# A change to a kernel

A Trainium2 kernel in Tile for eight cores. Each change is traced through the code before it is run; then its result is given, and at the end why.

## The inputs

From the reference program:

~~~python
kernel_name = 'mk_metaformer_d1_conv_nchw128_661d36'
_drawn_inputs = setup_float32
def setup_float32(seed: int = 0):
    np.random.seed(seed)
    _w = jnp.asarray
    def _rec_inputs():
        import jax
        import jax.numpy as jnp
        _gk = jax.random.key(0)
        x = 7.22e-05 + 1 * jax.random.normal(jax.random.fold_in(_gk, 1), (16, 128, 64, 64), jnp.float32)
        return x
    x = _rec_inputs()
    def _L0_conv_setup():
        import jax, jax.numpy as jnp
        import numpy as np
        from jax import lax
        DN = ('NCHW', 'OIHW', 'NCHW')
        key = jax.random.key(0)
        k1, k2, k3 = jax.random.split(key, 3)
        B, C, H, W = (16, 128, 64, 64)
        hid, ker = (128, 3)
        x = jax.random.normal(k1, (B, C, H, W), dtype=jnp.float32)
        W_is = jax.random.normal(k2, (4 * hid, C, 1, ker), dtype=jnp.float32) * 0.02
        b_is = jnp.zeros((4 * hid,), dtype=jnp.float32)
        W_ss = jax.random.normal(k3, (4 * hid, hid, 1, ker), dtype=jnp.float32) * 0.02
        b_ss = jnp.zeros((4 * hid,), dtype=jnp.float32)
        return {'x': x, 'W_is': W_is, 'b_is': b_is, 'W_ss': W_ss, 'b_ss': b_ss}
    _L0_conv_all = _L0_conv_setup()
    _L0_conv_in = {k: v for k, v in _L0_conv_all.items() if k in ('W_is', 'b_is', 'W_ss', 'b_ss', )}
    del _L0_conv_all
    def _L0_ffn_setup():
        import jax, jax.numpy as jnp
        import numpy as np
        BN_EPS = 1e-05
        key = jax.random.key(0)
        k1, k2, k3 = jax.random.split(key, 3)
        B, T, I, H = (64, 2048, 128, 128)
        x = jax.random.normal(k1, (B, T, I), dtype=jnp.float32)
        W = jax.random.normal(k2, (H, I), dtype=jnp.float32) * (1.0 / np.sqrt(I))
        V = jnp.linalg.qr(jax.random.normal(k3, (H, H), dtype=jnp.float32))[0]
        gamma = jnp.ones((H,), dtype=jnp.float32)
        beta = jnp.zeros((H,), dtype=jnp.float32)
        return {'x': x, 'W': W, 'V': V, 'gamma': gamma, 'beta': beta}
    _L0_ffn_all = _L0_ffn_setup()
    _L0_ffn_in = {k: v for k, v in _L0_ffn_all.items() if k in ('W', 'V', 'gamma', 'beta', )}
    del _L0_ffn_all
    return {
        "x": x,
        "L0_conv_W_is": _L0_conv_in["W_is"],
        "L0_conv_b_is": _L0_conv_in["b_is"],
        "L0_conv_W_ss": _L0_conv_in["W_ss"],
        "L0_conv_b_ss": _L0_conv_in["b_ss"],
        "L0_ffn_W": _L0_ffn_in["W"],
        "L0_ffn_V": _L0_ffn_in["V"],
        "L0_ffn_gamma": _L0_ffn_in["gamma"],
        "L0_ffn_beta": _L0_ffn_in["beta"],
    }
def setup_float32(seed=0):
    import zlib
    import numpy as np
    out = dict(_drawn_inputs(seed))
    spreads = {'L0_conv_b_is': (0.0, 0.1),
     'L0_conv_b_ss': (0.0, 0.1),
     'L0_ffn_gamma': (1.0, 0.551),
     'L0_ffn_beta': (0.0, 0.41)}
    factors = {'L0_conv_W_ss': 4.143}
    for name, (base, spread) in spreads.items():
        noise = np.random.default_rng([zlib.crc32(name.encode()), seed]).standard_normal(out[name].shape)
        drawn = base * np.exp(spread * noise) if base else spread * noise
        out[name] = jnp.asarray(drawn.astype(out[name].dtype))
    for name, factor in factors.items():
        out[name] = (out[name] * factor).astype(out[name].dtype)
    return out
def setup_inputs():
    return {k: jnp.asarray(v).astype(jnp.bfloat16) for k, v in setup_float32(0).items()}
~~~

## The kernel

This version passes the check below.

~~~python
import concourse.bass as bass
from concourse import mybir
from concourse.libnrt import PhysicalAddress, get_dma_mask_from_physical, logical_to_physical_core_id
from concourse.masks import make_identity
BF = mybir.dt.bfloat16
F32 = mybir.dt.float32
ALU = mybir.AluOpType
ACTF = mybir.ActivationFunctionType
ET = mybir.EngineType
NB = 2
HR, WC = 64, 64
NT = HR * WC
HP = 68
XP = 66
WARM = 6
RHO2 = 1.1
L = 8
SC = 128
STREAMS = [(0, 0, 2), (0, 256, 2), (0, 512, 4), (0, 1024, 4), (0, 1536, 4)]
STREAMS += [(b, t0, L) for b in range(NB) for t0 in range(0, NT, 1024) if b or t0 >= 2048]
PIECES = [(b, t0, SC * step) for b, t0, step in STREAMS]
def input_shard_spec():
    return {"x": (("core_a", "core_b", "hbm"), None, None, None)}
def kernel(tc, ins, outs):
    nc = tc.nc
    x_d = ins["x"].rearrange("b c h w -> c b (h w)")
    out_d = outs[0].rearrange("b c h w -> b c (h w)")
    out_c = outs[0].rearrange("b c h w -> c b (h w)")
    with (
        tc.sbuf_pool(name="const", bufs=1) as cp,
        tc.sbuf_pool(name="big", bufs=1) as bp,
        tc.sbuf_pool(name="work", bufs=2) as wp,
        tc.psum_pool(name="ps", bufs=1) as pp,
        tc.tile_pool(name="dram", bufs=2, space=bass.MemoryType.DRAM) as dp,
    ):
        X = bp.tile([128, NB, NT], BF, name="X")
        XY = bp.tile([128, NB, HR, XP], BF, name="XY")
        H = bp.tile([128, NB, HR, HP], BF, name="H")
        TH = bp.tile([128, NB, NT + WARM], BF, name="TH")
        GA = bp.tile([128, 7, NB * NT], BF, name="GA")
        Yv = XY[:].rearrange("p b h w -> p (b h w)")
        wis = GA[:, 0, 0:1536].rearrange("p (g c k) -> p g c k", g=4, k=3)
        wss = GA[:, 0, 1536:3072].rearrange("p (g c k) -> p g c k", g=4, k=3)
        wis_d = ins["L0_conv_W_is"].rearrange("(g o) c u k -> o g (c u) k", g=4)
        wss_d = ins["L0_conv_W_ss"].rearrange("(g o) c u k -> o g (c u) k", g=4)
        wT = cp.tile([128, 4, 5, 128], BF, name="wT")
        wv = cp.tile([128, 2, 128], BF, name="wv")
        gb = cp.tile([128, 2], BF, name="gb")
        nc.scalar.dma_start(out=wis, in_=wis_d)
        nc.sync.dma_start(out=X[:, :, 0:256], in_=x_d[:, :, 0:256])
        for k, name in ((1, "L0_conv_b_is"), (0, "L0_conv_b_ss")):
            nc.sync.dma_start(out=wT[127:128, :, k, :], in_=ins[name].rearrange("(u g o) -> u g o", u=1, g=4))
        nc.sync.dma_start(out=X[:, :, 256:512], in_=x_d[:, :, 256:512])
        nc.sync.dma_start(out=wss, in_=wss_d)
        ones = cp.tile([1, 512], BF, name="ones")
        nc.vector.memset(ones[:, 0:65], 1.0)
        nc.vector.memset(XY[:, :, :, 0:2], 0.0)
        nc.sync.dma_start(out=XY[127:128].rearrange("p b h w -> p (b h) w")[:, :, 1:66],
                          in_=ones[:, 0:65].rearrange("p (a w) -> p a w", a=1).to_broadcast([1, NB * HR, 65]))
        nc.sync.dma_start(out=X[:, :, 512:1536], in_=x_d[:, :, 512:1536])
        nc.sync.dma_start(out=X[:, :, 1536:4096], in_=x_d[:, :, 1536:4096])
        nc.sync.dma_start(out=wv[:, 0, :], in_=ins["L0_ffn_W"][:, :])
        nc.sync.dma_start(out=wv[:, 1, :], in_=ins["L0_ffn_V"][:, :])
        nc.sync.dma_start(out=gb[:, 0:1], in_=ins["L0_ffn_gamma"].rearrange("(o u) -> o u", u=1))
        nc.sync.dma_start(out=gb[:, 1:2], in_=ins["L0_ffn_beta"].rearrange("(o u) -> o u", u=1))
        warm = cp.tile([128, 1], F32, name="warm")
        nc.vector.memset(warm[:], 0.0)
        nc.scalar.activation(warm[:], warm[:], ACTF.Sigmoid)
        ident = cp.tile([128, 128], BF, name="ident")
        make_identity(nc, ident[:])
        onec = cp.tile([128, 1], BF, name="onec")
        nc.vector.memset(onec[:], 1.0 / 128)
        mhalf = cp.tile([128, 8], F32, name="mhalf")
        nc.vector.memset(mhalf[:], -0.5)
        zeros = cp.tile([128, 512], BF, name="zeros")
        nc.vector.memset(zeros[:], 0.0)
        nc.vector.memset(ones[:, 65:], 1.0)
        cen = cp.tile([128, 128], BF, name="cen")
        nc.vector.tensor_scalar(out=cen[:], in0=ident[:], scalar1=1.0 / 128, scalar2=None, op0=ALU.subtract)
        nident = cp.tile([128, 128], BF, name="nident")
        nc.vector.tensor_scalar(out=nident[:], in0=ident[:], scalar1=-1.0, scalar2=None, op0=ALU.mult)
        nc.gpsimd.memset(H[:, :, :, 0:2], 0.0)
        nc.gpsimd.memset(H[:, :, :, 66:68], 0.0)
        for b in range(NB):
            nc.sync.dma_start(out=TH[127:128, b, WARM:].rearrange("p (a w) -> p a w", w=512),
                              in_=ones[:].rearrange("p (a w) -> p a w", a=1).to_broadcast([1, 8, 512]))
        def bank(tag, shape, dt=F32):
            return pp.tile(shape, dt, name=tag)
        def spin(n, tag):
            t = bank(tag, [128, 512])
            for _ in range(n):
                nc.tensor.matmul(t[:], zeros[:, 0:128], zeros[:], start=True, stop=True)
        def prep_is(q):
            pt = bank(f"g{q}", [128, 2, 2, 128])
            for j in range(2):
                g = 2 * q + j
                for k in range(2):
                    nc.tensor.matmul(pt[:, j, k], wis[:, g, :, k], ident[:], start=(j == 0 and k == 0), stop=False)
                    nc.tensor.matmul(pt[:, j, k], wis[:, g, 127:128, k].to_broadcast([128, 128]), nident[:],
                                     start=False, stop=(j == 1 and k == 1))
            (nc.scalar.copy if q else nc.vector.tensor_copy)(wT[0:127, 2 * q:2 * q + 2, 0:2], pt[0:127])
        def prep_ss(q):
            pt = bank("ED"[q], [128, 2, 3, 128], BF)
            for j in range(2):
                for k in range(3):
                    nc.tensor.transpose(pt[:, j, k, :], wss[:, 2 * q + j, :, k], ident[:])
            return pt
        def copy_ss(eng, pt, g, n):
            (nc.scalar.copy if eng == "act" else nc.vector.tensor_copy)(wT[:, g:g + n, 2:5], pt[:, g % 2:g % 2 + n])
        class Fast:
            def __init__(self, src, dst, eps, dtag, vtag, rtag):
                self.src, self.dst, self.eps, self.tags = src, dst, eps, (dtag, vtag, rtag)
            def rows(self, t):
                return t[0:127].rearrange("p (a w) -> p a w", w=self.dst.shape[-1]) if len(self.dst.shape) == 3 else t[0:127]
            def centre(self):
                self.d = bank(self.tags[0], [128, 256])
                nc.tensor.matmul(self.d[:], cen[:], self.src, start=True, stop=True)
            def square(self):
                self.sq = wp.tile([128, 256], BF, name="sq")
                nc.scalar.activation(self.sq[:], self.d[:], ACTF.Square)
            def copy(self, eng=None):
                (eng or nc.scalar.copy)(self.dst, self.rows(self.d[:]))
            def var(self):
                self.v = bank(self.tags[1], [128, 2])
                for j in range(2):
                    nc.tensor.matmul(self.v[:, j:j + 1], self.sq[:, j * 128:(j + 1) * 128], onec[:], start=True, stop=True)
            def rstd(self):
                ve = wp.tile([128, 2], F32, name="vef")
                self.r = wp.tile([128, 2], BF, name="rf")
                nc.vector.tensor_scalar(out=ve[:], in0=self.v[:], scalar1=self.eps, scalar2=None, op0=ALU.add)
                nc.gpsimd.tensor_tensor(out=self.r[:], in0=ve[:], in1=mhalf[:, 0:2], op=ALU.pow)
            def spread(self):
                self.rb = bank(self.tags[2], [128, 256])
                for j in range(2):
                    nc.tensor.matmul(self.rb[:, j * 128:(j + 1) * 128], self.r[:, j:j + 1].to_broadcast([128, 128]),
                                     ident[:], start=True, stop=True)
            def scale(self):
                nc.vector.tensor_tensor(out=self.dst, in0=self.dst, in1=self.rows(self.rb[:]), op=ALU.mult)
        def xcols(b, r0, nr):
            return X[:, b, r0 * 64:(r0 + nr) * 64]
        def thcols(b, r0, nr):
            return TH[:, b, WARM + r0 * 64:WARM + (r0 + nr) * 64]
        bns = cp.tile([128, 32, 6], F32, name="bns")
        nbn = [0]
        def tok_add(b, r0, nr):
            blk = xcols(b, r0, nr).rearrange("p (a w) -> p a w", w=64)
            nc.gpsimd.tensor_tensor(out=blk, in0=blk, in1=H[:, b, r0:r0 + nr, 2:66], op=ALU.add)
        from collections import defaultdict
        jobs = defaultdict(list)
        def at(step, slot, fn):
            jobs[(step, slot)].append(fn)
        def run(step, slot):
            for fn in jobs.pop((step, slot), []):
                fn()
        def plan_unit(st, kind, s, q, b, r0):
            box = {}
            def f_cen():
                box["d"] = bank("D", [128, 256])
                nc.tensor.matmul(box["d"][:], cen[:], xcols(b, r0, 4), start=True, stop=True)
            def f_sq():
                box["sq"] = wp.tile([128, 256], BF, name="sq")
                nc.scalar.activation(box["sq"][:], box["d"][:], ACTF.Square)
            def f_cp(lo, hi):
                if kind == "x":
                    dst = XY[0:127, b, r0 + lo:r0 + hi, 2:66]
                    src = box["d"][0:127].rearrange("p (a w) -> p a w", w=64)[:, lo:hi]
                else:
                    dst = thcols(b, r0 + lo, hi - lo)[0:127]
                    src = box["d"][0:127, lo * 64:hi * 64]
                nc.scalar.copy(dst, src)
            def f_v():
                box["v"] = bank("E", [128, 2])
                for j in range(2):
                    nc.tensor.matmul(box["v"][:, j:j + 1], box["sq"][:, j * 128:(j + 1) * 128], onec[:],
                                     start=True, stop=True)
            def f_eps():
                if q == 0:
                    st["ve"] = wp.tile([128, 8], F32, name="ve")
                nc.vector.tensor_scalar(out=st["ve"][:, 2 * q:2 * q + 2], in0=box["v"][:],
                                        scalar1=1e-6 if kind == "x" else 1e-5, scalar2=None, op0=ALU.add)
            at(s, "pe1", f_cen)
            at(s, "act2", f_sq)
            at(s, "act3", lambda: f_cp(0, 1))
            at(s + 1, "act1", lambda: f_cp(1, 4))
            at(s + 1, "pe0", f_v)
            at(s + 1, "dve1", f_eps)
        def plan_single(kind, s, b, r0, rb_step, wx_step=None):
            st = {}
            plan_unit(st, kind, s, 0, b, r0)
            def f_pow():
                st["r"] = wp.tile([128, 2], BF, name="r2")
                nc.gpsimd.tensor_tensor(out=st["r"][:], in0=st["ve"][:, 0:2], in1=mhalf[:, 0:2], op=ALU.pow)
            def f_rb(tag="E"):
                st["rp"] = bank(tag, [128, 256])
                for j in range(2):
                    nc.tensor.matmul(st["rp"][:, j * 128:(j + 1) * 128], st["r"][:, j:j + 1].to_broadcast([128, 128]),
                                     ident[:], start=True, stop=True)
            def f_mul():
                if kind == "x":
                    blk = XY[0:127, b, r0:r0 + 4, 2:66]
                    rr = st["rp"][0:127, :].rearrange("p (a w) -> p a w", w=64)
                else:
                    blk = thcols(b, r0, 4)[0:127]
                    rr = st["rp"][0:127, :]
                nc.vector.tensor_tensor(out=blk, in0=blk, in1=rr, op=ALU.mult)
            at(s + 1, "pool", f_pow)
            if rb_step is not None:
                at(rb_step, "pe2", f_rb)
                at(rb_step, "dve2", f_mul)
            if wx_step is not None:
                plan_wx(wx_step, b, r0)
            return f_rb, f_mul
        rpad = {kind: cp.tile([128, 128], BF, name=f"rpad{kind}") for kind in "xt"}
        for t in rpad.values():
            nc.gpsimd.memset(t[:], 0.0)
        def plan_batch(kind, s, units):
            st = {}
            for q, (b, r0) in enumerate(units):
                plan_unit(st, kind, s + q, q, b, r0)
            n = 2 * len(units)
            def f_pow():
                nc.gpsimd.tensor_tensor(out=rpad[kind][:, 0:n], in0=st["ve"][:, 0:n], in1=mhalf[:, 0:n], op=ALU.pow)
            def f_rt():
                st["rt"] = bank("E", [128, 128])
                nc.tensor.matmul(st["rt"][:], rpad[kind][:], ident[:], start=True, stop=True)
            def f_rc():
                st["rs"] = wp.tile([8, 128], BF, name="rs")
                nc.vector.tensor_copy(out=st["rs"][0:n, :], in_=st["rt"][0:n, :])
                st["rd"] = dp.tile([8, 128], BF, name="rd")
                nc.sync.dma_start(out=st["rd"][0:n, :], in_=st["rs"][0:n, :])
                st["rb"] = wp.tile([128, 1024], BF, name="rb")
                nc.sync.dma_start(out=st["rb"][:, 0:n * 128],
                                  in_=st["rd"][0:n, :].rearrange("q t -> (q t)").partition_broadcast(128))
            def f_mul(q, b, r0):
                if kind == "x":
                    blk = XY[0:127, b, r0:r0 + 4, 2:66]
                    rr = st["rb"][0:127, q * 256:(q + 1) * 256].rearrange("p (a w) -> p a w", w=64)
                else:
                    blk = thcols(b, r0, 4)[0:127]
                    rr = st["rb"][0:127, q * 256:(q + 1) * 256]
                nc.gpsimd.tensor_tensor(out=blk, in0=blk, in1=rr, op=ALU.mult)
            e = s + len(units)
            at(e, "pool", f_pow)
            late = 1 if kind == "t" else 0
            at(e + 2 + late, "pe2", f_rt)
            at(e + 2 + late, "dve2", f_rc)
            for q, (b, r0) in enumerate(units):
                at(e + 4 + late + (2 if kind == "t" and units[0][1] == 40 else 1) * (q // 2), "pool", lambda q=q, b=b, r0=r0: f_mul(q, b, r0))
            return e + 7
        def make_wx(b, r0):
            box = {}
            def f_wx(tag="E"):
                box["w"] = bank(tag, [128, 256])
                nc.tensor.matmul(box["w"][:], wvT[:, 0, :], thcols(b, r0, 4), start=True, stop=True)
            def f_bn():
                nc.vector.bn_stats(out=bns[:, nbn[0], :], in_=box["w"][:])
                nbn[0] += 1
            return f_wx, f_bn
        def plan_wx(s, b, r0):
            f_wx, f_bn = make_wx(b, r0)
            at(s, "pe2", f_wx)
            at(s, "dve2", f_bn)
        cst = [None] * NB
        live = [dict() for _ in range(NB)]
        gates = [dict() for _ in range(NB)]
        shared = {}
        def lstm_is(b, s, which):
            for n in which:
                if n in (1, 2):
                    if b == 0:
                        shared[n] = bank(("a0", "a1")[n - 1], [128, NB, 64])
                    gates[b][n] = shared[n][:, b]
                else:
                    gates[b][n] = bank(f"{'o' if n == 0 else 'g'}{b}", [128, 64])[:]
                ap = gates[b][n]
                mm = nc.tensor.matmul(ap, wT[:, n, 1, :], XY[:, b, s, 2:66], start=True, stop=False)
                nc.tensor.matmul(ap, wT[:, n, 0, :], XY[:, b, s, 1:65], start=False, stop=(s == 0))
                if n in (1, 2) and b:
                    tc.add_manual_dep(mm.ins, live[0][n].ins.name,
                                      mybir.DependencyInfo(mybir.DependencyClass.Sync, mybir.DependencyReason.DATA),
                                      reason="one engine at a time in a PSUM bank")
        def lstm_ss(b, s, which):
            if s == 0:
                return
            for n in which:
                for k in range(3):
                    nc.tensor.matmul(gates[b][n], wT[:, n, 2 + k, :], H[:, b, s - 1, 1 + k:65 + k],
                                     start=False, stop=(k == 2))
        def act_ifg(b, s):
            m = live[b]
            for key, n, fn in (("f", 1, ACTF.Sigmoid), ("i", 0, ACTF.Sigmoid), ("g", 3, ACTF.Tanh)):
                if n == 1 and s == 0:
                    continue
                m[key] = wp.tile([128, 64], BF, name=f"{key}g{b}")
                m[n] = nc.scalar.activation(m[key][:], gates[b][n], fn)
        def act_o(b):
            m = live[b]
            m["oo"] = wp.tile([128, 64], BF, name=f"oo{b}")
            m[2] = nc.scalar.activation(m["oo"][:], gates[b][2], ACTF.Sigmoid)
        def dve_fc(b, s):
            m = live[b]
            if s:
                m["fc"] = wp.tile([128, 64], F32, name=f"fc{b}")
                nc.vector.tensor_tensor(out=m["fc"][:], in0=m["f"][:], in1=cst[b][:], op=ALU.mult)
        def dve_ig(b):
            m = live[b]
            m["ig"] = wp.tile([128, 64], BF, name=f"ig{b}")
            nc.vector.tensor_tensor(out=m["ig"][:], in0=m["i"][:], in1=m["g"][:], op=ALU.mult)
        def dve_add(b, s):
            m = live[b]
            c = wp.tile([128, 64], F32, name=f"c{b}")
            if s:
                nc.vector.tensor_tensor(out=c[:], in0=m["fc"][:], in1=m["ig"][:], op=ALU.add)
            else:
                nc.vector.tensor_copy(out=c[:], in_=m["ig"][:])
            cst[b] = c
        def act_c(b):
            live[b]["th"] = wp.tile([128, 64], BF, name=f"th{b}")
            nc.scalar.activation(live[b]["th"][:], cst[b][:], ACTF.Tanh)
        def dve_h(b, s):
            nc.vector.tensor_tensor(out=H[:, b, s, 2:66], in0=live[b]["oo"][:], in1=live[b]["th"][:], op=ALU.mult)
        wvT = cp.tile([128, 2, 128], BF, name="wvT")
        wbox = {}
        wn = cp.tile([128, 1], BF, name="wn")
        bmw = cp.tile([128, 128], BF, name="bmw")
        y0 = cp.tile([128, len(STREAMS) * SC], BF, name="y0")
        TAGS = ["a0", "g0", "o0", "a1", "g1", "o1", "D", "E"]
        def prep_w():
            wbox["p"] = bank("E", [128, 2, 128])
            nc.tensor.matmul(wbox["p"][:, 0], wv[:, 0, :], ident[:], start=True, stop=False)
            nc.tensor.matmul(wbox["p"][:, 0], wv[:, 0, 127:128].to_broadcast([128, 128]), nident[:],
                             start=False, stop=False)
            nc.tensor.matmul(wbox["p"][:, 1], wv[:, 1, :], ident[:], start=False, stop=True)
        def prep_wc():
            nc.vector.tensor_scalar(out=wn[:], in0=wv[:, 0, 127:128], scalar1=-1.0, scalar2=None, op0=ALU.mult)
            nc.gpsimd.memset(bmw[:], 0.0)
            nc.gpsimd.memset(y0[:], 0.5)
            for b in range(NB):
                nc.gpsimd.memset(TH[:, b, 0:WARM], 0.0)
            nc.vector.tensor_copy(out=wvT[:], in_=wbox["p"][:])
        def start():
            two = lambda t, r0: t[:, :, r0 * 64:(r0 + 2) * 64]
            F = [Fast(two(X, 2 * i), None, 1e-6, ("o0", "o1")[i], "DE"[i], ("o0", "E")[i]) for i in range(2)]
            for i, f in enumerate(F):
                f.dst = XY[0:127, :, 2 * i:2 * i + 2, 2:66]
                f.rows = lambda t: t[0:127].rearrange("p (b a w) -> p b a w", b=2, w=64)
            F += [Fast(xcols(b, 4, 4), XY[0:127, b, 4:8, 2:66], 1e-6, ("D", "a0")[b], "E", "E") for b in range(NB)]
            spin(5, "a0")
            F[0].centre()
            F[0].square()
            F[1].centre()
            F[1].square()
            F[0].copy()
            F[1].copy()
            spin(1, "a0")
            for f in F[:2]:
                f.var()
                f.rstd()
            spin(1, "a0")
            prep_is(0)
            prep_is(1)
            F[0].spread()
            F[0].scale()
            F[2].centre()
            F[3].centre()
            F[2].square()
            F[1].spread()
            F[1].scale()
            F[2].copy(nc.vector.tensor_copy)
            lstm_is(0, 0, (0, 3))
            lstm_is(1, 0, (0, 3))
            ss0 = prep_ss(0)
            lstm_is(0, 0, (2,))
            ss1 = prep_ss(1)
            act_ifg(0, 0)
            dve_ig(0)
            dve_add(0, 0)
            copy_ss("dve", ss0, 0, 2)
            F[3].square()
            act_ifg(1, 0)
            F[3].copy()
            dve_ig(1)
            act_c(0)
            act_o(0)
            lstm_is(1, 0, (2,))
            dve_h(0, 0)
            copy_ss("act", ss1, 3, 1)
            copy_ss("dve", ss1, 2, 1)
            dve_add(1, 0)
            act_o(1)
            lstm_is(0, 1, (1, 0, 3))
            lstm_is(1, 1, (0, 3))
            act_c(1)
            dve_h(1, 0)
            box = {}
            def f_v():
                box["v"] = bank("E", [128, 4])
                for j in range(4):
                    nc.tensor.matmul(box["v"][:, j:j + 1], F[2 + j // 2].sq[:, j % 2 * 128:(j % 2 + 1) * 128], onec[:],
                                     start=True, stop=True)
            def f_eps():
                box["ve"] = wp.tile([128, 8], F32, name="ve")
                nc.vector.tensor_scalar(out=box["ve"][:, 0:4], in0=box["v"][:], scalar1=1e-6, scalar2=None, op0=ALU.add)
            def f_pow():
                r = wp.tile([128, 8], BF, name="r")
                nc.gpsimd.tensor_tensor(out=r[:, 0:4], in0=box["ve"][:, 0:4], in1=mhalf[:, 0:4], op=ALU.pow)
                for b in range(NB):
                    F[2 + b].r = r[:, 2 * b:2 * b + 2]
            at(1, "pe0", f_v)
            at(1, "dve1", f_eps)
            at(1, "pool", f_pow)
            for b, f in enumerate(F[2:]):
                at(2 + b, "pe2", f.spread)
                at(2 + b, "dve2", f.scale)
        gbox = {}
        flag = cp.tile([1, 1], mybir.dt.int32, name="flag")
        def g_mm():
            gbox["g"] = bank("E", [128, 128])
            nc.tensor.matmul(gbox["g"][:], wv[:, 1, :], wv[:, 1, :], start=True, stop=True)
        def g_rows():
            rs = wp.tile([128, 1], F32, name="rowsum")
            nc.vector.tensor_reduce(out=rs[:], in_=gbox["g"][:], axis=mybir.AxisListType.X, op=ALU.add,
                                    apply_absolute_value=True)
            gbox["big"] = wp.tile([128, 1], BF, name="big")
            nc.vector.tensor_scalar(out=gbox["big"][:], in0=rs[:], scalar1=RHO2, scalar2=None, op0=ALU.is_gt)
        def g_count():
            gbox["n"] = bank("E", [1, 1])
            nc.tensor.matmul(gbox["n"][:], gbox["big"][:], onec[:], start=True, stop=True)
        def g_flag():
            nc.vector.tensor_scalar(out=flag[:], in0=gbox["n"][:], scalar1=0.0, scalar2=None, op0=ALU.is_gt)
        at(9, "pe2", g_mm)
        at(9, "dve2", g_rows)
        at(10, "pe2", g_count)
        at(10, "dve2", g_flag)
        def batch_units(k):
            return [(0, 8 * k), (1, 8 * k), (0, 8 * k + 4), (1, 8 * k + 4)]
        for j, (b, r0) in enumerate([(0, 8), (1, 8), (0, 12), (1, 12)]):
            plan_single("x", j + 1, b, r0, j + 4)
        for k in range(2, 8):
            plan_batch("x", 8 * (k - 1) - 3, batch_units(k))
        at(8, "pe2", prep_w)
        at(8, "dve2", prep_wc)
        for k in range(6):
            for j, (b, r0) in enumerate(batch_units(k)):
                at(8 * k + 4 + 4 * (j // 2), "pool", lambda b=b, r0=r0: tok_add(b, r0, 4))
            e = plan_batch("t", 8 * (k + 1) + 1, batch_units(k))
            for j, (b, r0) in enumerate(batch_units(k)):
                if k < 5 or j < 2:
                    plan_wx(e + j + (1 if k == 5 else 0), b, r0)
        f_wx, f_bn = make_wx(0, 48)
        at(63, "pe2", f_wx)
        at(63, "dve2", f_bn)
        for r0, st, steps in ((48, 53, (57, 58, None, None)), (52, 57, (59, 60, None, None))):
            for b in range(NB):
                at(r0 + 3, "pool", lambda b=b, r0=r0: tok_add(b, r0, 4))
                plan_single("t", st + b, b, r0, steps[b], steps[2 + b])
        last = []
        for b in range(NB):
            at(59, "pool", lambda b=b: tok_add(b, 56, 4))
            last.append(plan_single("t", 61 + b, b, 56, None))
        def tok_add_last(b):
            blk = xcols(b, 60, 4).rearrange("p (a w) -> p a w", w=64)
            nc.vector.tensor_tensor(out=blk, in0=blk, in1=H[:, b, 60:64, 2:66], op=ALU.add)
        at(63, "dve3", lambda: tok_add_last(0))
        ORDER = {ET.PE, ET.Activation, ET.DVE}
        with tc.manual_schedule(engines=ORDER):
            start()
            for s in range(1, HR):
                lstm_ss(0, s, (1, 0, 3))
                act_ifg(0, s)
                dve_fc(0, s)
                dve_ig(0)
                lstm_is(0, s, (2,))
                lstm_ss(0, s, (2,))
                run(s, "pe0")
                run(s, "act1")
                act_o(0)
                run(s, "dve1")
                dve_add(0, s)
                lstm_is(1, s, (1, 0, 3) if s == 4 else (1,))
                lstm_ss(1, s, (1, 0, 3))
                run(s, "pe1")
                act_ifg(1, s)
                lstm_is(1, s, (2,))
                lstm_ss(1, s, (2,))
                act_c(0)
                dve_fc(1, s)
                dve_ig(1)
                dve_h(0, s)
                dve_add(1, s)
                run(s, "pe2")
                run(s, "act2")
                act_o(1)
                run(s, "act3")
                run(s, "dve2")
                if s + 1 < HR:
                    lstm_is(0, s + 1, (1, 0, 3))
                    if s + 1 != 4:
                        lstm_is(1, s + 1, (0, 3))
                act_c(1)
                dve_h(1, s)
                run(s, "dve3")
                run(s, "pool")
            tok_add_last(1)
            F = [Fast(xcols(b, 60, 4), thcols(b, 60, 4)[0:127], 1e-5, f"a{b}", f"g{b}", f"g{b}") for b in range(NB)]
            W = {u: make_wx(*u) for u in [(0, 44), (1, 44), (1, 48), (0, 52), (1, 52), (0, 56), (1, 56), (0, 60), (1, 60)]}
            def wx(b, r0, tag):
                W[b, r0][0](tag)
            def bn(b, r0):
                W[b, r0][1]()
            F[0].centre()
            F[0].square()
            last[0][0]("D")
            last[1][0]("E")
            F[1].centre()
            F[1].square()
            F[0].copy()
            F[1].copy()
            last[0][1]()
            last[1][1]()
            F[0].var()
            F[0].rstd()
            wx(0, 44, "o0")
            wx(1, 44, "o1")
            bn(0, 44)
            F[1].var()
            F[1].rstd()
            bn(1, 44)
            wx(1, 48, "D")
            bn(1, 48)
            spin(3, "a0")
            F[0].spread()
            F[0].scale()
            wx(0, 52, "E")
            wx(1, 52, "o0")
            bn(0, 52)
            bn(1, 52)
            spin(3, "a0")
            F[1].spread()
            F[1].scale()
            wx(0, 60, "o1")
            wx(0, 56, "D")
            wx(1, 56, "E")
            bn(0, 60)
            bn(0, 56)
            bn(1, 56)
            wx(1, 60, "a0")
            bn(1, 60)
            spin(14, "a1")
        assert not jobs, sorted(jobs)
        bad = nc.values_load(flag[0:1, 0:1], min_val=0, max_val=1)
        mv = cp.tile([128, 3], F32, name="mv")
        nc.vector.memset(mv[:, 0:1], 1.0)
        nc.vector.bn_aggr(out=mv[:, 1:3], in_=bns[:].rearrange("p a b -> p (a b)"))
        allmv = cp.tile([128, 8, 3], F32, name="allmv")
        with tc.collective(replica_groups=[list(range(8))], shared_outs=[allmv[:], GA[:]], sems=1 + len(PIECES)) as cc:
            inc = cc.remote_dma_broadcast_einops(allmv[:], mv[:], remote_sem=cc.sems[0], repeat="R p c -> S p R c")
            cc.wait_inc(cc.sems[0], inc, acquire=[allmv[:]])
            tot = cp.tile([128, 2], F32, name="tot")
            nc.vector.bn_aggr(out=tot[:], in_=allmv[:].rearrange("p r c -> p (r c)"))
            rstd = cp.tile([128, 1], F32, name="rstd")
            ve = cp.tile([128, 1], F32, name="vetot")
            nc.vector.tensor_scalar(out=ve[:], in0=tot[:, 1:2], scalar1=1e-5, scalar2=None, op0=ALU.add)
            nc.gpsimd.tensor_tensor(out=rstd[:], in0=ve[:], in1=mhalf[:, 0:1], op=ALU.pow)
            sc = cp.tile([128, 1], F32, name="sc")
            nc.vector.tensor_tensor(out=sc[:], in0=rstd[:], in1=gb[:, 0:1], op=ALU.mult)
            dg = cp.tile([128, 2, 128], BF, name="dg")
            nc.vector.tensor_scalar(out=dg[:, 0], in0=ident[:], scalar1=sc[:], scalar2=None, op0=ALU.mult)
            nc.vector.scalar_tensor_tensor(out=bmw[:, 127:128], in0=tot[:, 0:1], scalar=sc[:], in1=gb[:, 1:2],
                                           op0=ALU.mult, op1=ALU.subtract)
            nc.vector.scalar_tensor_tensor(out=dg[:, 1], in0=ident[:], scalar=sc[:], in1=dg[:, 0],
                                           op0=ALU.mult, op1=ALU.subtract)
            wps = bank("E", [128, 128])
            for j in range(2):
                nc.tensor.matmul(wps[:], wv[:, 0, :], dg[:, j], start=(j == 0), stop=False)
                nc.tensor.matmul(wps[:], wn[:].to_broadcast([128, 128]), dg[:, j], start=False, stop=False)
            nc.tensor.matmul(wps[:], bmw[:], nident[:], start=False, stop=True)
            wsT = cp.tile([128, 128], BF, name="wsT")
            nc.vector.tensor_copy(out=wsT[:], in_=wps[:])
            YP = NT + L
            HF = H[:, 0].rearrange("p h w -> p (h w)")
            def ycol(b, first, step):
                base = b * YP + L - 1 + first
                return Yv[:, base:base + (SC - 1) * step + 1:step]
            def ywarm(i, w):
                return HF[:, (2 * (i % 8) + w % 2) * SC:(2 * (i % 8) + w % 2 + 1) * SC]
            for i, (b, t0, step) in enumerate(STREAMS):
                if t0 == 0:
                    for w in range(2):
                        nc.gpsimd.memset(ywarm(i, w)[:, 0:8 // step], 0.0)
            def rnn_step(i, w, slot):
                b, t0, step = STREAMS[i]
                p = bank(TAGS[2 * slot + w % 2], [128, SC])
                tb = t0 + w
                nc.tensor.matmul(p[:], wsT[:], TH[:, b, tb:tb + (SC - 1) * step + 1:step], start=True, stop=False)
                if w == 0:
                    rhs = y0[:, i * SC:(i + 1) * SC]
                elif w <= WARM:
                    rhs = ywarm(i, w - 1)
                else:
                    rhs = ycol(b, t0 + w - WARM, step)
                nc.tensor.matmul(p[:], wvT[:, 1, :], rhs, start=False, stop=True)
                if w < WARM:
                    s0 = (WARM - 1 - w) // step + 1 if t0 == 0 else 0
                    nc.scalar.activation(ywarm(i, w)[:, s0:], p[:, s0:], ACTF.Sigmoid)
                else:
                    nc.scalar.activation(ycol(b, t0 + w - WARM + 1, step), p[:], ACTF.Sigmoid)
            Yb = Yv[:, 0:NB * YP].rearrange("p (b c) -> p b c", b=NB)
            with tc.If(bad > 0):
                nc.vector.memset(Yb[:, :, L - 1:L], 0.0)
                with tc.For_i(0, NT, L) as t:
                    for u in range(L):
                        p = bank("E", [128, NB])
                        nc.tensor.matmul(p[:], wsT[:], TH[:, :, bass.ds(t + (WARM + u), 1)], start=True, stop=False)
                        nc.tensor.matmul(p[:], wvT[:, 1, :], Yb[:, :, bass.ds(t + (L + u - 1), 1)],
                                         start=False, stop=True)
                        nc.scalar.activation(Yb[:, :, bass.ds(t + (L + u), 1)], p[:].rearrange("p (b u) -> p b u", u=1),
                                             ACTF.Sigmoid)
                for i, (b, t0, step) in enumerate(STREAMS):
                    k0 = -(-(WARM + 1) // step) if t0 == 0 else 0
                    base = b * YP + L + t0 + k0 * step - WARM - 1
                    nc.vector.tensor_copy(out=y0[:, i * SC + k0:(i + 1) * SC],
                                          in_=Yv[:, base:base + (SC - k0 - 1) * step + 1:step])
            def finish(b, t0, n):
                nc.vector.tensor_tensor(out=X[:, b, t0:t0 + n], in0=X[:, b, t0:t0 + n],
                                        in1=Yv[:, b * YP + L + t0:b * YP + L + t0 + n], op=ALU.add)
            AFTER = [[], [], [], [0, 1, 2]] + [[q - 1] for q in range(4, len(PIECES))]
            AFTER[-1].append(len(PIECES) - 1)
            def send(q):
                b, t0, n = PIECES[q]
                col = b * NT + t0
                for arm in tc.SwitchCoreId([ET.Pool, ET.SP]):
                    rank = arm.logical % 8
                    first = logical_to_physical_core_id(arm.logical - rank, arm.node_id_4, trn_type="TRN2")
                    if rank:
                        dst = PhysicalAddress.from_phys(first, node_id=arm.node_id_4)
                        mask = get_dma_mask_from_physical(int(arm) % 128, first)
                        cc.remote_dma(GA[:, rank - 1, col:col + n], X[:, b, t0:t0 + n], remote_sem=cc.sems[1 + q],
                                      pid=dst.pnc, routing_id=dst.rid, dma_engine_mask=mask)
                    else:
                        total = sum(bin(get_dma_mask_from_physical(
                            logical_to_physical_core_id(arm.logical + r, arm.node_id_4, trn_type="TRN2"), first)).count("1")
                            for r in range(1, 8))
                        nc.sync.dma_start(out=out_d[b, :, t0:t0 + n], in_=X[:, b, t0:t0 + n])
                        for u in AFTER[q]:
                            ub, ut, un = PIECES[u]
                            uc = ub * NT + ut
                            cc.wait_inc(cc.sems[1 + u], total, acquire=[GA[:, :, uc:uc + un]])
                            nc.sync.dma_start(out=out_c[:, 2 + ub:16:2, ut:ut + un], in_=GA[:, :, uc:uc + un])
            active, nxt = [[i, 0] for i in range(4)], 4
            while any(active):
                ended = []
                with tc.manual_schedule(engines=ORDER):
                    while not ended:
                        for slot, st in enumerate(active):
                            if st:
                                rnn_step(*st, slot)
                                st[1] += 1
                                if st[1] == WARM + STREAMS[st[0]][2]:
                                    ended.append(st[0])
                                    finish(*PIECES[st[0]])
                                    active[slot] = None
                for q in ended:
                    send(q)
                for slot in range(4):
                    if active[slot] is None and nxt < len(STREAMS):
                        active[slot] = [nxt, 0]
                        nxt += 1
~~~

## The check

Each version is built for the chip and then run in the instruction-level simulator with its race detector on. The run must end, and the outputs must be finite and agree with the reference within bounds. A version can fail by a data race, a semaphore race, a deadlock, NaN or inf, wrong values, a read of memory that it has not written, or a refusal by the build. The simulator fills memory that was never written with NaN and refuses most reads of bytes that still belong to an earlier tile. Tile gives a tile its slot at its first write; tiles of one tag take their slots in the order in which the code first writes them, while other ready work may be reordered; a deadlock over slots is found when the kernel is built. The race detector takes semaphore waits and drains, with what follows from them, as order. Queue order serves between TensorE's matmuls and transposes, except in the row-tile case below; on another engine it does not order a compute instruction's write after an earlier compute instruction's read, whatever the distance. It also counts as data races, when nothing orders them, two engines on one PSUM bank and 32-partition quadrant, reads included; two matmuls from different row tiles of one tiling mode into one bank and quadrant; and two Pool instructions in which different Q7 cores both read or both write the same 16 partitions, the cores being counted from each operand's start partition. A wait on an engine's compute instruction covers its earlier compute instructions. Most reads of SBUF or PSUM bytes last written under another tensor's name are refused, padding included.

## Change 1, to the kernel above

~~~diff
--- before.py
+++ after.py
@@ -445,23 +445,29 @@
                 at(8 * k + 4 + 4 * (j // 2), "pool", lambda b=b, r0=r0: tok_add(b, r0, 4))
             e = plan_batch("t", 8 * (k + 1) + 1, batch_units(k))
             for j, (b, r0) in enumerate(batch_units(k)):
-                if k < 5 or j < 2:
+                if k < 5 or j < 1:
                     plan_wx(e + j + (1 if k == 5 else 0), b, r0)
-        f_wx, f_bn = make_wx(0, 48)
-        at(63, "pe2", f_wx)
-        at(63, "dve2", f_bn)
         for r0, st, steps in ((48, 53, (57, 58, None, None)), (52, 57, (59, 60, None, None))):
             for b in range(NB):
                 at(r0 + 3, "pool", lambda b=b, r0=r0: tok_add(b, r0, 4))
                 plan_single("t", st + b, b, r0, steps[b], steps[2 + b])
-        last = []
+        def last_rows(r0, dtag, vtag, rtag):
+            return Fast(X[:, :, r0 * 64:(r0 + 2) * 64], TH[0:127, :, WARM + r0 * 64:WARM + (r0 + 2) * 64], 1e-5,
+                        dtag, vtag, rtag)
+        def tok_last(eng, b0, nb, r0):
+            blk = X[:, b0:b0 + nb, r0 * 64:(r0 + 2) * 64].rearrange("p b (a w) -> p b a w", w=64)
+            eng.tensor_tensor(out=blk, in0=blk, in1=H[:, b0:b0 + nb, r0:r0 + 2, 2:66], op=ALU.add)
+        U = [last_rows(60, "D", "E", "a0"), last_rows(62, "D", "E", "E")]
+        at(61, "pool", lambda: tok_last(nc.gpsimd, 0, 2, 60))
+        at(63, "pe0", U[0].centre)
+        at(63, "act1", U[0].square)
+        at(63, "act2", U[0].copy)
+        at(63, "pe1", U[0].var)
+        at(63, "dve2", U[0].rstd)
+        at(63, "dve2b", lambda: tok_last(nc.vector, 0, 1, 62))
         for b in range(NB):
             at(59, "pool", lambda b=b: tok_add(b, 56, 4))
-            last.append(plan_single("t", 61 + b, b, 56, None))
-        def tok_add_last(b):
-            blk = xcols(b, 60, 4).rearrange("p (a w) -> p a w", w=64)
-            nc.vector.tensor_tensor(out=blk, in0=blk, in1=H[:, b, 60:64, 2:66], op=ALU.add)
-        at(63, "dve3", lambda: tok_add_last(0))
+            plan_single("t", 60 + b, b, 56, 62 + b)
         ORDER = {ET.PE, ET.Activation, ET.DVE}
         with tc.manual_schedule(engines=ORDER):
             start()
@@ -497,86 +503,76 @@
                     lstm_is(0, s + 1, (1, 0, 3))
                     if s + 1 != 4:
                         lstm_is(1, s + 1, (0, 3))
+                run(s, "dve2b")
                 act_c(1)
                 dve_h(1, s)
-                run(s, "dve3")
                 run(s, "pool")
-            tok_add_last(1)
-            F = [Fast(xcols(b, 60, 4), thcols(b, 60, 4)[0:127], 1e-5, f"a{b}", f"g{b}", f"g{b}") for b in range(NB)]
-            W = {u: make_wx(*u) for u in [(0, 44), (1, 44), (1, 48), (0, 52), (1, 52), (0, 56), (1, 56), (0, 60), (1, 60)]}
-            def wx(b, r0, tag):
-                W[b, r0][0](tag)
-            def bn(b, r0):
-                W[b, r0][1]()
-            F[0].centre()
-            F[0].square()
-            last[0][0]("D")
-            last[1][0]("E")
-            F[1].centre()
-            F[1].square()
-            F[0].copy()
-            F[1].copy()
-            last[0][1]()
-            last[1][1]()
-            F[0].var()
-            F[0].rstd()
-            wx(0, 44, "o0")
-            wx(1, 44, "o1")
-            bn(0, 44)
-            F[1].var()
-            F[1].rstd()
-            bn(1, 44)
-            wx(1, 48, "D")
-            bn(1, 48)
-            spin(3, "a0")
-            F[0].spread()
-            F[0].scale()
-            wx(0, 52, "E")
-            wx(1, 52, "o0")
-            bn(0, 52)
-            bn(1, 52)
-            spin(3, "a0")
-            F[1].spread()
-            F[1].scale()
-            wx(0, 60, "o1")
-            wx(0, 56, "D")
-            wx(1, 56, "E")
-            bn(0, 60)
-            bn(0, 56)
-            bn(1, 56)
-            wx(1, 60, "a0")
-            bn(1, 60)
+            tok_last(nc.vector, 1, 1, 62)
+            def cols(b, r0):
+                return TH[:, :, WARM + r0 * 64:WARM + (r0 + 2) * 64] if b is None else thcols(b, r0, 4)
+            def wx(tag, *units):
+                t = bank(tag, [128, 256 * len(units)])
+                for i, u in enumerate(units):
+                    nc.tensor.matmul(t[:, 256 * i:256 * (i + 1)], wvT[:, 0, :], cols(*u), start=True, stop=True)
+                def stats():
+                    nc.vector.bn_stats(out=bns[:, nbn[0], :], in_=t[:])
+                    nbn[0] += 1
+                return stats
+            bn1 = wx("o0", (1, 40), (0, 44))
+            bn2 = wx("g0", (1, 44), (0, 48))
+            bn1()
+            spin(1, "a1")
+            U[1].centre()
+            U[1].square()
+            U[1].copy()
+            U[0].spread()
+            U[0].scale()
+            bn3 = wx("o1", (1, 48), (0, 52))
+            bn4 = wx("g1", (1, 52), (0, 56))
+            spin(1, "a1")
+            U[1].var()
+            U[1].rstd()
+            bn2()
+            bn3()
+            bn5 = wx("o0", (1, 56), (None, 60))
+            spin(2, "a1")
+            U[1].spread()
+            U[1].scale()
+            bn6 = wx("a0", (None, 62))
+            bn4()
+            bn6()
+            bn5()
             spin(14, "a1")
         assert not jobs, sorted(jobs)
         bad = nc.values_load(flag[0:1, 0:1], min_val=0, max_val=1)
         mv = cp.tile([128, 3], F32, name="mv")
         nc.vector.memset(mv[:, 0:1], 1.0)
-        nc.vector.bn_aggr(out=mv[:, 1:3], in_=bns[:].rearrange("p a b -> p (a b)"))
+        nc.vector.bn_aggr(out=mv[:, 1:3], in_=bns[:, 0:nbn[0]].rearrange("p a b -> p (a b)"))
         allmv = cp.tile([128, 8, 3], F32, name="allmv")
         with tc.collective(replica_groups=[list(range(8))], shared_outs=[allmv[:], GA[:]], sems=1 + len(PIECES)) as cc:
             inc = cc.remote_dma_broadcast_einops(allmv[:], mv[:], remote_sem=cc.sems[0], repeat="R p c -> S p R c")
             cc.wait_inc(cc.sems[0], inc, acquire=[allmv[:]])
             tot = cp.tile([128, 2], F32, name="tot")
             nc.vector.bn_aggr(out=tot[:], in_=allmv[:].rearrange("p r c -> p (r c)"))
-            rstd = cp.tile([128, 1], F32, name="rstd")
-            ve = cp.tile([128, 1], F32, name="vetot")
-            nc.vector.tensor_scalar(out=ve[:], in0=tot[:, 1:2], scalar1=1e-5, scalar2=None, op0=ALU.add)
-            nc.gpsimd.tensor_tensor(out=rstd[:], in0=ve[:], in1=mhalf[:, 0:1], op=ALU.pow)
-            sc = cp.tile([128, 1], F32, name="sc")
-            nc.vector.tensor_tensor(out=sc[:], in0=rstd[:], in1=gb[:, 0:1], op=ALU.mult)
+            bnv = cp.tile([128, 3], F32, name="bnv")
+            ve, rstd, sc = bnv[:, 0:1], bnv[:, 1:2], bnv[:, 2:3]
             dg = cp.tile([128, 2, 128], BF, name="dg")
-            nc.vector.tensor_scalar(out=dg[:, 0], in0=ident[:], scalar1=sc[:], scalar2=None, op0=ALU.mult)
-            nc.vector.scalar_tensor_tensor(out=bmw[:, 127:128], in0=tot[:, 0:1], scalar=sc[:], in1=gb[:, 1:2],
-                                           op0=ALU.mult, op1=ALU.subtract)
-            nc.vector.scalar_tensor_tensor(out=dg[:, 1], in0=ident[:], scalar=sc[:], in1=dg[:, 0],
-                                           op0=ALU.mult, op1=ALU.subtract)
-            wps = bank("E", [128, 128])
-            for j in range(2):
-                nc.tensor.matmul(wps[:], wv[:, 0, :], dg[:, j], start=(j == 0), stop=False)
-                nc.tensor.matmul(wps[:], wn[:].to_broadcast([128, 128]), dg[:, j], start=False, stop=False)
-            nc.tensor.matmul(wps[:], bmw[:], nident[:], start=False, stop=True)
             wsT = cp.tile([128, 128], BF, name="wsT")
-            nc.vector.tensor_copy(out=wsT[:], in_=wps[:])
+            def weights():
+                nc.vector.tensor_scalar(out=ve, in0=tot[:, 1:2], scalar1=1e-5, scalar2=None, op0=ALU.add)
+                nc.gpsimd.tensor_tensor(out=rstd, in0=ve, in1=mhalf[:, 0:1], op=ALU.pow)
+                nc.vector.tensor_tensor(out=sc, in0=rstd, in1=gb[:, 0:1], op=ALU.mult)
+                nc.vector.tensor_scalar(out=dg[:, 0], in0=ident[:], scalar1=sc, scalar2=None, op0=ALU.mult)
+                nc.vector.scalar_tensor_tensor(out=bmw[:, 127:128], in0=tot[:, 0:1], scalar=sc, in1=gb[:, 1:2],
+                                               op0=ALU.mult, op1=ALU.subtract)
+                nc.vector.scalar_tensor_tensor(out=dg[:, 1], in0=ident[:], scalar=sc, in1=dg[:, 0],
+                                               op0=ALU.mult, op1=ALU.subtract)
+                wps = bank("E", [128, 128])
+                for j in range(2):
+                    nc.tensor.matmul(wps[:], wv[:, 0, :], dg[:, j], start=(j == 0), stop=False)
+                    nc.tensor.matmul(wps[:], wn[:].to_broadcast([128, 128]), dg[:, j], start=False, stop=False)
+                nc.tensor.matmul(wps[:], bmw[:], nident[:], start=False, stop=True)
+                nc.vector.tensor_copy(out=wsT[:], in_=wps[:])
             YP = NT + L
             HF = H[:, 0].rearrange("p h w -> p (h w)")
             def ycol(b, first, step):
@@ -607,6 +603,7 @@
                     nc.scalar.activation(ycol(b, t0 + w - WARM + 1, step), p[:], ACTF.Sigmoid)
             Yb = Yv[:, 0:NB * YP].rearrange("p (b c) -> p b c", b=NB)
             with tc.If(bad > 0):
+                weights()
                 nc.vector.memset(Yb[:, :, L - 1:L], 0.0)
                 with tc.For_i(0, NT, L) as t:
                     for u in range(L):
@@ -621,6 +618,7 @@
                     base = b * YP + L + t0 + k0 * step - WARM - 1
                     nc.vector.tensor_copy(out=y0[:, i * SC + k0:(i + 1) * SC],
                                           in_=Yv[:, base:base + (SC - k0 - 1) * step + 1:step])
+            weights()
             def finish(b, t0, n):
                 nc.vector.tensor_tensor(out=X[:, b, t0:t0 + n], in0=X[:, b, t0:t0 + n],
                                         in1=Yv[:, b * YP + L + t0:b * YP + L + t0 + n], op=ALU.add)
~~~

### Trace

1. The hunks, in the diff's order.
 - (a) `j < 2` becomes `j < 1` for k=5, and the separate (0,48) `make_wx` goes.
 - (b) `U`, `last_rows`, `tok_last` and step 61/63 jobs use tags D, E and a0, and X, H and TH rows 60 to 63. Rows 56 move to `plan_single("t", 60 + b, b, 56, 62 + b)`.
 - (c) Slot `dve2b` replaces `dve3`.
 - (d) The tail is rewritten with `wx` taking one or two units into [128,256] or [128,512] banks, with `bn1` to `bn6`.
 - (e) `bn_aggr` reads `bns[:, 0:nbn[0]]`.
 - (f) `weights()` runs inside the `If` and again after it, with `bnv` holding ve, rstd and sc.

2. Statistics coverage. k=0..4 give 20 units and k=5 gives (0,40), so 21 records. The tail adds (1,40), (0,44), (1,44), (0,48), (1,48), (0,52), (1,52), (0,56), (1,56), (None,60) and (None,62). That is 11 blocks of 256, so 32 blocks in all, each once. Records: 21+6=27, so `nbn[0]` is 27 when the aggregate is traced. Records 27 to 31 are neither written nor read.

3. Do unequal records weigh correctly? Five records cover 512 columns and the rest 256. The existing `mv[:, 0:1]` is set to 1.0 as a count before a second `bn_aggr`, which shows that a record carries its count. Two matmuls with `start=True` share a bank; by the Trainium skill's PSUM page, the second clears bits in the bank and not data, so the first half survives. 512 fp32 is exactly 2 KiB.

4. Rows 56. b=0: centre pe1@60, square and first copy @60, rest of the copy act1@61, var pe0@61, eps dve1@61, pow pool@61, spread pe2@62, multiply dve2@62. b=1 is one step later and ends at pe2@63 and dve2@63. `tok_add(b,56,4)` is at the end of step 59, after `dve_h(1,59)` has written the last H row. All steps are at most 63, so the `assert not jobs` holds.

5. Bank E over steps 61 to 63: var (0,56), eps; wx (0,40), bn; var (1,56), eps; spread (0,56), mul; then at 63 `U[0].var` at pe1 and spread (1,56) at pe2. Can PE and DVE wait on each other? `at(63, "dve2", U[0].rstd)` is registered before the `plan_single` loop, so DVE runs rstd and then the multiply. PE issues var, then needs rstd's read before the spread may take E. DVE rstd needs only var. The orders agree, and there is no cycle.

6. Bank D at 63. `U[0].centre` at pe0 follows D of (1,56), whose last read is the act1@62 copy. Act then does square at act1 and copy at act2; PE's var at pe1 needs only the square. `act_ifg(0,63)` ahead of the square needs gates issued before pe0. This closes.

7. Are rows 60 to 63 of X complete? `tok_last(nc.gpsimd, 0, 2, 60)` at pool@61 reads H rows 60 and 61 of both batches, after `dve_h(1,61)`. `dve2b`@63 comes after `dve_h(0,63)` and takes b=0 rows 62, 63; the call after the loop takes b=1 after `dve_h(1,63)`. Each row is added once. The operands are SBUF only, start at partition 0 and have three free dims, so GpSimd touches no PSUM.

8. Shapes in `Fast`. dst is TH[0:127, :, 128 columns], i.e. [127,2,128]; `rows` splits 256 into (a w) with w=128, giving [127,2,128]. src X[:, :, 128] is [128,2,128], batch-major like dst. The last TH column index is 6+4096, equal to `NT + WARM`. Row 127 of TH keeps its ones.

9. Tail order. PE: wx o0, wx g0, spin, U1 centre D, U0 spread a0, wx o1, wx g1, spin, U1 var E, wx o0, spin, U1 spread E, wx a0, spin. DVE: `tok_last` for b=1, bn1, U0 scale, U1 rstd, bn2, bn3, U1 scale, bn4, bn6, bn5. The second o0 waits for bn1, E for U1's rstd (and earlier the (1,56) multiply), a0 for U0's scale. Every awaited DVE instruction needs only earlier PE work. o0, g0, o1, g1, a0 and a1 were last read by gate activations, which Tile orders. Act's U1 square and copy follow centre. bn5 reads rows 56 after the dve2@63 multiply and rows 60 after U0's scale; (0,44) and (1,44) were multiplied at pool@60. No TH block is read unscaled.

10. `sq`, `vef` and `rf` have two slots; U0 and U1 take one each, and their earlier holders have been read. `ve` and `r2` rotate a step apart with the pow and spread reading in between.

11. `weights()` in the `If`. Can the code after it read wsT unwritten when the branch is skipped? The second call rewrites ve, rstd, sc, both halves of dg, the bmw column and wsT before `rnn_step`, under the same names. `dg[:, 1]` reads `dg[:, 0]`, written two instructions earlier. tot is written before the `If`, and bmw, wn and y0 far earlier. When taken, the loop reads the wsT from the first call, and the second call writes equal values; Tile adds the write-after-read waits.

12. dg, bnv and wsT get their slots at a first write that is now inside the conditional. With `bufs=1` and one tile per name, no other tile holds those slots. Bank E inside is read by the tensor_copy before the loop's `p` takes it. `bnv` is written by column on DVE and GpSimd; the chain ve, pow, sc is a tracked dependency. The printed lines show nothing that breaks here.

13. Weighing. No count, bank order or unwritten read failed. The riskiest new access is wsT, first written in a skippable branch and read after it; the unconditional second `weights()` closes it. Next is bank E at step 63, closed by the registration order on dve2. The forecast is that the version passes.

Verdict before the run: it passes the check (chance of passing: 85 in 100).

### Result

The version passed the check.

## Why change 1 passed

A near version deadlocked:

~~~text
concourse.bass_interp.DeadlockException: Deadlock detected!
Tile E_6285 (needed by I-6286, InstMatmult from kernel.py::196) is waiting for a slot of tag 'E' (without tag= or offset=, a tile's tag is its name) of pool 'ps' (bufs=1); all of that tag's slots are held by E_6262.
If the tiles on a line above must be live at the same time, raise bufs= for their tag or give some of them another tag.
Core 0, ins I-6287, InstMatmult from kernel.py::196 deadlocked waiting for instruction I-6286, InstMatmult from kernel.py::196 to start in instruction I-6287
[cut]
~~~

From that version to this one:

~~~diff
--- before.py
+++ after.py
@@ -452,7 +452,4 @@
                 at(r0 + 3, "pool", lambda b=b, r0=r0: tok_add(b, r0, 4))
                 plan_single("t", st + b, b, r0, steps[b], steps[2 + b])
-        for b in range(NB):
-            at(59, "pool", lambda b=b: tok_add(b, 56, 4))
-            plan_single("t", 60 + b, b, 56, 62 + b)
         def last_rows(r0, dtag, vtag, rtag):
             return Fast(X[:, :, r0 * 64:(r0 + 2) * 64], TH[0:127, :, WARM + r0 * 64:WARM + (r0 + 2) * 64], 1e-5,
@@ -469,4 +466,7 @@
         at(63, "dve2", U[0].rstd)
         at(63, "dve2b", lambda: tok_last(nc.vector, 0, 1, 62))
+        for b in range(NB):
+            at(59, "pool", lambda b=b: tok_add(b, 56, 4))
+            plan_single("t", 60 + b, b, 56, 62 + b)
         ORDER = {ET.PE, ET.Activation, ET.DVE}
         with tc.manual_schedule(engines=ORDER):
~~~

The place most likely to break is tag `E` at step 63, which has one slot (`bufs=1`). PE takes it twice: `U[0].var` in `pe1`, then the (1,56) spread `f_rb` in `pe2`. The spread cannot take `E` until `U[0].rstd` has read the variance. DVE runs its `dve2` jobs in registration order, and `manual_schedule` holds PE, Activation and DVE to that order.

Here `at(63, "dve2", U[0].rstd)` is registered before `plan_single("t", 60 + b, b, 56, 62 + b)`. DVE therefore reads the variance, `E` frees, the spread runs, and the multiply follows.

The near version registers the `plan_single` loop first. DVE then meets `f_mul` for (1,56) before `U[0].rstd`. The multiply waits for the spread, the spread waits for `E`, and `E` waits for `rstd`, which is queued behind the multiply.

The message fits. `kernel.py::196` counts to the matmul in `f_rb`, and `E_6285` is the bank it asks for. `E_6262`, the holder, is `U[0].var`'s bank: tiles of one tag are first written in code order, and that is the last `E` tile the code writes before this spread's. The one-slot rule comes from the message and from `bufs=1`; the order comes from the code. Tile finds this deadlock while building, so no program would reach a chip.

The trace in hindsight. Step 5 decided it: it found the two `E` users at step 63 and closed them by registration order, which is what the near version reverses. Step 13 still ranked `wsT` above it as the riskiest place.

Step 8 is false in "The last TH column index is 6+4096": 4102 is the column count, so the last index is 4101. Step 9 is false in "needs only earlier PE work": `U[0].scale`, which the later `a0` bank awaits, also needs `U[0].copy` on Activation, issued earlier at step 63, so no cycle arises.

Step 3 inferred from `mv` that a `bn_stats` record carries its count. The pass supports merging 512-column and 256-column records in the simulator.

To carry over. When jobs are moved into shared step slots under a manual schedule, check for each one-slot PSUM tag that the engine reading the earlier tile queues that read before any instruction that needs the later tile.
